# Re-phased software pipeline for the cross-attention, second layernorm and router phase on all engines, with output stores moved to the Activation queue

A Trainium2 kernel in raw Bass, reviewed for correctness before it was run.

## The reference

~~~python
import numpy as np
import jax
import jax.numpy as jnp
def _softmax(x, axis=-1):
    return jax.nn.softmax(x, axis=axis)
def _gelu(x):
    return jax.nn.gelu(x, approximate=True)
def _silu(x):
    return jax.nn.silu(x)
def _sigmoid(x):
    return jax.nn.sigmoid(x)
def _layernorm(x, axis=-1, eps=1e-05):
    m = jnp.mean(x, axis=axis, keepdims=True)
    v = jnp.var(x, axis=axis, keepdims=True)
    return (x - m) / jnp.sqrt(v + eps)
def _scatter_add(tgt, idx, src, axis=0):
    return tgt.at[idx].add(src)
def _segment_sum(src, seg, n):
    return jax.ops.segment_sum(src, seg, n)
kernel_name = 'mk_decoder_postln_d1_seqx_r8_d3d1ed'
def setup_inputs(seed: int=0):
    np.random.seed(seed)
    _w = jnp.asarray
    def _rec_inputs():
        import jax
        import jax.numpy as jnp
        _rk = jax.random.key(seed)
        x = 7.22e-05 + 1 * jax.random.normal(jax.random.fold_in(_rk, 1), (64, 64, 256), jnp.float32)
        _lenS = 64 - jax.random.randint(jax.random.fold_in(_rk, 7), (64,), 0, max(1, 64 // 4) + 1, jnp.int32)
        _lenS2 = 64 - jax.random.randint(jax.random.fold_in(_rk, 8), (64,), 0, max(1, 64 // 4) + 1, jnp.int32)
        _ctx_2048P = jax.random.normal(jax.random.fold_in(_rk, 11), (64, 16, 256), jnp.float32)
        _ctx_2048c = jax.random.dirichlet(jax.random.fold_in(_rk, 511), 0.3 * jnp.ones((16,), jnp.float32), (64, 64))
        _ctx_2048t = jnp.einsum('bsk,bkd->bsd', _ctx_2048c, _ctx_2048P)
        _ctx_2048t = _ctx_2048t * jax.lax.rsqrt(jnp.mean(jnp.square(_ctx_2048t)) + 1e-12) * 0.953939
        ctx_2048 = 4.13588e-05 + 0.999923 * (_ctx_2048t + 0.3 * jax.random.normal(jax.random.fold_in(_rk, 611), (64, 64, 256), jnp.float32))
        return (x, ctx_2048)
    x, ctx_2048 = _rec_inputs()
    def _L0_attn_setup():
        import jax, jax.numpy as jnp
        import numpy as np
        B, S, D, H = (2, 256, 256, 16)
        HD = D // H
        NEG = jnp.float32(-1000000000.0)
        key = jax.random.key(seed)
        ks = jax.random.split(key, 6)
        slopes = np.array([2 ** (-8.0 * (i + 1) / H) for i in range(H)], dtype=np.float32)
        return {'hidden_states': jax.random.normal(ks[0], (B, S, D), jnp.float32), 'qkv_w': jax.random.normal(ks[1], (3 * D, D), jnp.float32) * (1.0 / np.sqrt(D)), 'qkv_b': jax.random.normal(ks[2], (3 * D,), jnp.float32) * 0.01, 'out_w': jax.random.normal(ks[3], (D, D), jnp.float32) * (1.0 / np.sqrt(D)), 'out_b': jax.random.normal(ks[4], (D,), jnp.float32) * 0.01, 'alibi_slopes': jnp.asarray(slopes)}
    _L0_attn_all = _L0_attn_setup()
    _L0_attn_in = {k: v for k, v in _L0_attn_all.items() if k in ('qkv_w', 'qkv_b', 'out_w', 'out_b', 'alibi_slopes')}
    del _L0_attn_all
    def _L0_xattn_setup():
        import jax, jax.numpy as jnp
        import numpy as np
        B, S, DIM, HD = (4, 128, 256, 128)
        H = DIM // HD
        GN_EPS = 0.001
        def _decay_masks(n_heads, seq_len):
            gam = 1.0 - 2.0 ** (-5.0 - jnp.arange(n_heads, dtype=jnp.float32))
            idx = jnp.arange(seq_len, dtype=jnp.float32)
            expo = idx[None, :] - idx[:, None]
            D = jnp.where(expo[None, :, :] <= 0, gam[:, None, None] ** expo[None, :, :], 0.0)
            return D / jnp.sqrt(D.sum(axis=-1))[:, None, :]
        key = jax.random.key(seed)
        ks = jax.random.split(key, 8)
        x = jax.random.normal(ks[0], (B, S, DIM), dtype=jnp.float32)
        k = jax.random.normal(ks[1], (B, S, DIM), dtype=jnp.float32)
        v = jax.random.normal(ks[2], (B, S, DIM), dtype=jnp.float32)
        Wh = jax.random.normal(ks[3], (H, HD, HD), dtype=jnp.float32) / np.sqrt(HD)
        wg_w = jax.random.normal(ks[4], (DIM, DIM), dtype=jnp.float32) / np.sqrt(DIM)
        wo_w = jax.random.normal(ks[5], (DIM, DIM), dtype=jnp.float32) / np.sqrt(DIM)
        gn_gamma = jnp.ones((DIM,), dtype=jnp.float32)
        gn_beta = jnp.zeros((DIM,), dtype=jnp.float32)
        return {'x': x, 'k': k, 'v': v, 'Wh': Wh, 'wg_w': wg_w, 'wo_w': wo_w, 'gn_gamma': gn_gamma, 'gn_beta': gn_beta}
    _L0_xattn_all = _L0_xattn_setup()
    _L0_xattn_in = {k: v for k, v in _L0_xattn_all.items() if k in ('Wh', 'wg_w', 'wo_w', 'gn_gamma', 'gn_beta')}
    del _L0_xattn_all
    def _L0_ffn_setup():
        import jax, jax.numpy as jnp
        import numpy as np
        B, S, H = (2, 64, 256)
        E, I, K = (64, 176, 6)
        NS = 2
        SH_I = I * NS
        key = jax.random.key(seed)
        ks = jax.random.split(key, 6)
        s = 0.02
        return {'hidden_states': jax.random.normal(ks[0], (B, S, H), jnp.float32), 'gate_w': jax.random.normal(ks[1], (E, H), jnp.float32) * s, 'experts_w1': jax.random.normal(ks[2], (E, I, H), jnp.float32) * s, 'experts_w2': jax.random.normal(ks[3], (E, H, I), jnp.float32) * s, 'shared_gate_up': jax.random.normal(ks[4], (2 * SH_I, H), jnp.float32) * s, 'shared_down': jax.random.normal(ks[5], (H, SH_I), jnp.float32) * s}
    _L0_ffn_all = _L0_ffn_setup()
    _L0_ffn_in = {k: v for k, v in _L0_ffn_all.items() if k in ('gate_w', 'experts_w1', 'experts_w2', 'shared_gate_up', 'shared_down')}
    del _L0_ffn_all
    return {'x': x, 'ctx_2048': ctx_2048, 'L0_attn_qkv_w': _L0_attn_in['qkv_w'], 'L0_attn_qkv_b': _L0_attn_in['qkv_b'], 'L0_attn_out_w': _L0_attn_in['out_w'], 'L0_attn_out_b': _L0_attn_in['out_b'], 'L0_attn_alibi_slopes': _L0_attn_in['alibi_slopes'], 'L0_xattn_Wh': _L0_xattn_in['Wh'], 'L0_xattn_wg_w': _L0_xattn_in['wg_w'], 'L0_xattn_wo_w': _L0_xattn_in['wo_w'], 'L0_xattn_gn_gamma': _L0_xattn_in['gn_gamma'], 'L0_xattn_gn_beta': _L0_xattn_in['gn_beta'], 'L0_ffn_gate_w': _L0_ffn_in['gate_w'], 'L0_ffn_experts_w1': _L0_ffn_in['experts_w1'], 'L0_ffn_experts_w2': _L0_ffn_in['experts_w2'], 'L0_ffn_shared_gate_up': _L0_ffn_in['shared_gate_up'], 'L0_ffn_shared_down': _L0_ffn_in['shared_down']}
def reference(x, ctx_2048, L0_attn_qkv_w, L0_attn_qkv_b, L0_attn_out_w, L0_attn_out_b, L0_attn_alibi_slopes, L0_xattn_Wh, L0_xattn_wg_w, L0_xattn_wo_w, L0_xattn_gn_gamma, L0_xattn_gn_beta, L0_ffn_gate_w, L0_ffn_experts_w1, L0_ffn_experts_w2, L0_ffn_shared_gate_up, L0_ffn_shared_down):
    import jax
    import jax.numpy as jnp
    def _L0_attn_ref(hidden_states, qkv_w, qkv_b, out_w, out_b, alibi_slopes):
        import jax, jax.numpy as jnp
        import numpy as np
        B, S, D, H = (2, 256, 256, 16)
        HD = D // H
        NEG = jnp.float32(-1000000000.0)
        b, s, d = hidden_states.shape
        qkv = hidden_states @ qkv_w.T + qkv_b
        q, k, v = jnp.split(qkv, 3, axis=-1)
        q = q.reshape(b, s, H, HD)
        k = k.reshape(b, s, H, HD)
        v = v.reshape(b, s, H, HD)
        scale = 1.0 / np.sqrt(HD)
        scores = jnp.einsum('bqhd,bkhd->bhqk', q, k) * scale
        pos = jnp.arange(s)
        rel = (pos[None, :] - pos[:, None]).astype(jnp.float32)
        bias = alibi_slopes[:, None, None] * rel
        causal = pos[None, :] <= pos[:, None]
        scores = jnp.where(causal[None, None], scores + bias[None], NEG)
        attn = jax.nn.softmax(scores, axis=-1)
        out = jnp.einsum('bhqk,bkhd->bqhd', attn, v).reshape(b, s, d)
        out = out @ out_w.T + out_b
        return out
    def _L0_xattn_ref(x, k, v, Wh, wg_w, wo_w, gn_gamma, gn_beta):
        import jax, jax.numpy as jnp
        import numpy as np
        B, S, DIM, HD = (4, 128, 256, 128)
        H = DIM // HD
        GN_EPS = 0.001
        def _decay_masks(n_heads, seq_len):
            gam = 1.0 - 2.0 ** (-5.0 - jnp.arange(n_heads, dtype=jnp.float32))
            idx = jnp.arange(seq_len, dtype=jnp.float32)
            expo = idx[None, :] - idx[:, None]
            D = jnp.where(expo[None, :, :] <= 0, gam[:, None, None] ** expo[None, :, :], 0.0)
            return D / jnp.sqrt(D.sum(axis=-1))[:, None, :]
        b, s, dim = x.shape
        h, hd, _ = Wh.shape
        xh = x.reshape(b, s, h, hd)
        kh = k.reshape(b, s, h, hd)
        vh = v.reshape(b, s, h, hd)
        Q = jnp.einsum('bshd,hde->bshe', xh, Wh)
        K = jnp.einsum('bshd,hde->bshe', kh, Wh)
        V = jnp.einsum('bshd,hde->bshe', vh, Wh)
        scores = jnp.einsum('bshe,bthe->bhst', Q, K) / jnp.sqrt(jnp.float32(hd))
        Dn = _decay_masks(h, s)
        masked = scores * Dn[None, :, :, :]
        A = jnp.maximum(jnp.abs(masked.sum(axis=0)), 1.0)
        O = jnp.einsum('hst,bthe->bshe', A, V).reshape(b, s, dim)
        mu = O.mean(axis=-1, keepdims=True)
        var = O.var(axis=-1, keepdims=True)
        Y = (O - mu) / jnp.sqrt(var + GN_EPS) * gn_gamma + gn_beta
        W = jax.nn.relu(x @ wg_w)
        return W * Y @ wo_w
    def _L0_ffn_ref(hidden_states, gate_w, experts_w1, experts_w2, shared_gate_up, shared_down):
        import jax, jax.numpy as jnp
        import numpy as np
        B, S, H = (2, 64, 256)
        E, I, K = (64, 176, 6)
        NS = 2
        SH_I = I * NS
        orig_shape = hidden_states.shape
        x = hidden_states.reshape(-1, orig_shape[-1])
        router_logits = x @ gate_w.T
        probs = jax.nn.softmax(router_logits, axis=-1)
        topk_w, topk_idx = jax.lax.top_k(probs, K)
        topk_w = topk_w / jnp.sum(topk_w, axis=-1, keepdims=True)
        combine = jnp.sum(jax.nn.one_hot(topk_idx, E, dtype=x.dtype) * topk_w[..., None], axis=1)
        h = jax.nn.silu(jnp.einsum('th,eih->tei', x, experts_w1))
        y = jnp.einsum('tei,ehi->teh', h, experts_w2)
        routed_out = jnp.einsum('teh,te->th', y, combine)
        gu = x @ shared_gate_up.T
        g, u = jnp.split(gu, 2, axis=-1)
        shared_out = jax.nn.silu(g) * u @ shared_down.T
        return (routed_out + shared_out).reshape(orig_shape)
    x = _layernorm(x + _L0_attn_ref(x, L0_attn_qkv_w, L0_attn_qkv_b, L0_attn_out_w, L0_attn_out_b, L0_attn_alibi_slopes), axis=-1)
    x = _layernorm(x + _L0_xattn_ref(x, ctx_2048, ctx_2048, L0_xattn_Wh, L0_xattn_wg_w, L0_xattn_wo_w, L0_xattn_gn_gamma, L0_xattn_gn_beta), axis=-1)
    x = _layernorm(x + _L0_ffn_ref(x, L0_ffn_gate_w, L0_ffn_experts_w1, L0_ffn_experts_w2, L0_ffn_shared_gate_up, L0_ffn_shared_down), axis=-1)
    return x
_drawn_inputs = setup_inputs
def setup_inputs(seed=0):
    import zlib
    import numpy as np
    out = dict(_drawn_inputs(seed))
    spreads = {'L0_xattn_gn_gamma': (1.0, 0.2), 'L0_xattn_gn_beta': (0.0, 0.1)}
    factors = {'L0_attn_qkv_b': 4.73,
     'L0_attn_out_b': 6.032,
     'L0_ffn_gate_w': 3.251,
     'L0_ffn_experts_w1': 3.101,
     'L0_ffn_experts_w2': 3.077,
     'L0_ffn_shared_gate_up': 2.843,
     'L0_ffn_shared_down': 2.843}
    for name, (base, spread) in spreads.items():
        noise = np.random.default_rng([zlib.crc32(name.encode()), seed]).standard_normal(out[name].shape)
        drawn = base * np.exp(spread * noise) if base else spread * noise
        out[name] = jnp.asarray(drawn.astype(out[name].dtype))
    for name, factor in factors.items():
        out[name] = (out[name] * factor).astype(out[name].dtype)
    return out
~~~

## The kernel before

This version passed the check below.

Parts that the change does not touch are left out, as marked.

~~~python
from contextlib import ExitStack
import numpy as np
import concourse.bass as bass
from concourse import mybir
F32 = mybir.dt.float32
BF16 = mybir.dt.bfloat16
I32 = mybir.dt.int32
U32 = mybir.dt.uint32
ACT = mybir.ActivationFunctionType
ALU = mybir.AluOpType
AX = mybir.AxisListType.X
P = 128
B, S, D = 64, 64, 256
T = B * S
NT = T // P
H, HD = 16, 16
RH = 2
E, I, K = 64, 176, 6
IC = I // 2
SH = 2 * I
SC = SH // IC
BLOCKS = T * K // P + E
FILL = 4
BW = BLOCKS + 8
WS = 4
ROW = D + 2 * K
NOWHERE = 1 << 20
ORDER = [8 * m + 2 * (2 * g2 + g1) + par for g1 in range(2) for g2 in range(2) for m in range(2) for par in range(2)]
LN_EPS, GN_EPS = 1e-5, 1e-3
PER_TILE = {"pt_ready": 2, "pt_evac": 2}
CREDIT = 6
def decoder_layer(nc, a, out):
    listd = nc.dram_tensor("expert_rows", ((BLOCKS + 2 * FILL) * P, ROW), F32, kind="Internal").ap()
    yd = nc.dram_tensor("expert_results", (T * K, D), F32, kind="Internal").ap()
    with ExitStack() as ctx:
        def sb(name, shape, dt=F32):
            return ctx.enter_context(nc.sbuf_tensor(name, shape, dt))
        sems = {}
        def sem(name):
            if name not in sems:
                sems[name] = ctx.enter_context(nc.semaphore(name))
# ... lines 42 to 49 left out
        def credit(eng, *names):
            for name in names:
                eng.sem_inc(sem(name), CREDIT * PER_TILE.get(name, 1))
        def tiles(eng, lags, ways=2):
            deep = -(-max(l for l, _ in lags) // ways) * ways
            for s in range(deep):
# ... lines 56 to 91 left out
        consts = {}
        def const(name, src, shape, dt=F32):
            consts[name] = (sb("c_" + name, shape, dt), src)
            return consts[name][0]
# ... lines 96 to 147 left out
        for name in ("ln1", "gn", "ln2", "ln3"):
            for u in range(2):
                ln[name, u] = (sb(f"{name}_r{u}", [P, D]), sb(f"{name}_st{u}", [P, 6]), sb(f"{name}_mv{u}", [P, 2]),
                               sb(f"{name}_ve{u}", [P, 1]), sb(f"{name}_rs{u}", [P, 1]), sb(f"{name}_y{u}", [P, D]))
        for u in range(2):
            ln["ln3", 2 + u] = ln["gn", u]
        xb = [sb(f"xb{u}", [P, D]) for u in range(2)]
        cbt = [sb(f"cbt{u}", [P, 2, P]) for u in range(4)]
# ... lines 156 to 168 left out
        topi = [sb(f"topi{u}", [P, 8], U32) for u in range(2)]
        tope = sb("tope", [P, NT, K])
        ntop = [sb(f"ntop{u}", [P, 1]) for u in range(2)]
        wexp = [sb(f"wexp{u}", [P, K]) for u in range(2)]
        wsum = [sb(f"wsum{u}", [P, 1]) for u in range(2)]
        winv = [sb(f"winv{u}", [P, 1]) for u in range(2)]
        weights = sb("weights", [P, NT, K])
        hot = [sb(f"hot{u}", [P, K, E], BF16) for u in range(2)]
        rank = sb("rank", [P, NT, E])
        count = sb("count", [P, E])
        start = sb("start", [P, E])
# ... lines 180 to 218 left out
        psum = ctx.enter_context(nc.psum_tensor("psum", [P, 8, 512], F32))
# ... lines 220 to 227 left out
        ps_z, ps_w = bank(0), psum[:, 0, D:2 * D].rearrange("p (c n) -> p c n", c=2)
        ps_co, ps_ct, ps_cr, ps_lg, ps_x2t = [psum[:, i, 0:D] for i in (1, 6)], bank(2), psum[:, 3, 0:D], psum[:, 4, 0:E], bank(5)
        ps_before, ps_total = psum[:, 7, 0:E], psum[:, 7, E:2 * E]
        ps_g, ps_u = ([psum[0:IC, i, :].rearrange("p (c n) -> p c n", c=SC) for i in b] for b in ((0, 5), (1, 6)))
# ... lines 232 to 234 left out
        block = ctx.enter_context(nc.Block())
        def rows(t):
            return bass.ds(t * P, P)
        def slot(buf, t):
            names = "bcd"[:len(buf.shape) - 2]
            spaced = " ".join(names)
            return buf[:, bass.ds(t, 1)].rearrange(f"p a {spaced} -> p (a {names[0]}) {' '.join(names[1:])}")
        def load(eng, dst, src, name):
            eng.dma_start(dst, src).then_inc(sem(name), 16)
        def ld(name, k, u, n=1):
            return sem(f"{name}{u}"), 16 * n * (k + 1)
        def stored(name, k, u):
            return sem(f"{name}{u}"), 16 * (k + 1)
        def prime(eng, *names):
            for name in names:
                n = primed[0]
                primed[0] += 1
                eng.dma_start(junk[0:1, n:n + 1], a["ident"][0:1, n:n + 1]).then_inc(sem(name), 16)
        def two(stage):
            return lambda k, u: stage(2 * k + u // 2, u % 2)
        primed = [0]
# ... lines 256 to 259 left out
        def _(sp):
            for t_, src in consts.values():
                sp.dma_start(t_[:], src).then_inc(sem("consts"), 16)
            prime(sp, "out_st0", "out_st1", "out_st2", "out_st3")
            sp.wait_ge(sem("zeroed"), 4)
            def load_twice(dst, src, t, name):
                for copy in range(2):
                    for c in range(2):
                        sp.dma_start(dst[:, c, :, copy, :], src[c * P:(c + 1) * P, bass.ds(t * P, P)]
                                     .rearrange("p (b s) -> p b s", b=2)).then_inc(sem(name), 16)
            def load_a(k, u):
# ... lines 271 to 273 left out
                sp.wait_ge(*ev("xnb_done", t - 2))
                load(sp, xn[u][:], a["x"][rows(2 * k + u), :], f"xn_ld{u}")
            def fill(k, u):
                for i in range(2):
                    sp.dma_start(listd[bass.ds((2 * (2 * k + u) + i) * FILL * P, FILL * P), :]
                                 .rearrange("(h p) n -> p h n", p=P), zeros[:]).then_inc(sem("filled"), 16)
            tiles(sp, [(0, load_a), (0, fill)])
            sp.dma_start(listd[BLOCKS * P:(BLOCKS + FILL) * P, :].rearrange("(h p) n -> p h n", p=P), zeros[:])\
              .then_inc(sem("filled"), 16)
            def load_b(k, u):
                t = 4 * k + u
                sp.wait_ge(*ev("a_added", t - 4))
                load(sp, cbt[u][:], a["ctx_t"][:, bass.ds(t * P, P)].rearrange("(c p) n -> p c n", p=P), f"cbt_ld{u}")
            tiles(sp, [(0, load_b)], ways=4)
            def load_c(k, u):
                t = 4 * k + u
                sp.wait_ge(*ev("zw_ready", t - 4))
                load(sp, cn[u][:], a["ctx"][rows(t), :], f"cn_ld{u}")
            tiles(sp, [(0, load_c)], ways=4)
            sp.wait_ge(*ev("gu_ready", NT - 1))
            sp.wait_ge(*ev("x2t_kept", NT - 1))
            def load_weights(e, i):
                sp.dma_start(w1[:, i:i + 1, :].rearrange("p a (c n) -> p (a c) n", c=2),
# ... lines 297 to 309 left out
                    done = sp.value_load(first[0:1, bass.ds(e - WS + 1, 1)], min_val=0, max_val=BLOCKS)
                    sp.wait_ge(sem("w_ld"), 32 * e)
                    settle(sp)
                    sp.wait_ge(sem("y_ready"), done + CREDIT)
                    settle(sp)
                    load_weights(e, i)
            groups = sp.value_load(groups_n[0:1, 0:1], min_val=1, max_val=BLOCKS // 4)
            for u in range(4):
                sp.wait_ge(sem(f"y_out{u}"), (groups + 1) * 16)
                settle(sp)
            def load_e(k, u):
                t = 4 * k + u
                sp.wait_ge(*ev("ln3_sum", t - 4))
                load(sp, y6[u].rearrange("p k n -> p (k n)"),
                     yd.rearrange("(t k) n -> t (k n)", k=K)[rows(t), :], f"y6_ld{u}")
            def store_e(k, u):
                t = 4 * k + u
                sp.wait_ge(*ev("ln3_done", t))
                sp.dma_start(out[rows(t), :], ln["ln3", u][5][:]).then_inc(sem(f"out_st{u}"), 16)
            tiles(sp, [(0, load_e), (4, store_e)], ways=4)
            for u in range(4):
                sp.wait_ge(sem(f"out_st{u}"), 16 * (NT // 4 + 1))
        @block.tensor
        def _(pe):
            pe.wait_ge(sem("consts"), n_const)
            credit(pe, "s_half", "qk_ready", "v_ready", "s_ready", "pt_ready", "o_ready", "ot_ready", "r_ready",
                   "xbt_ready", "mxt_ready", "a_added", "zw_ready", "co_ready", "ct_ready",
                   "cr_ready", "x2t_ready", "lg_ready", "gu_ready", "rank_ready", "sd_ready",
                   "ux_ready", "h_ready", "ht_ready", "y_ready")
            for h in range(RH):
                m = pe.matmul(ps_ot[:, h, :], wht[:, h, :], wht[:, h, :], start=True, stop=True)
            m.then_inc(sem("m2_ready"), 1)
            pe.wait_ge(sem("m2_done"), 1)
            def project(k, u):
                t = 2 * k + u
                pe.wait_ge(*ld("xt_ld", k, u, 4))
                pe.wait_ge(*ev("q_evac", t - 1))
# ... lines 347 to 397 left out
            def attend(k, u):
# ... lines 399 to 407 left out
                q.then_inc(sem("o_ready"), 1)
            tiles(pe, [(0, project), (2, out_transpose), (1, prob_transpose), (2, out_project),
                       (0, scores), (1, attend)])
            pe.wait_ge(*ev("ln1_sum", NT - 1))
            def b_transpose(k, u):
                t = 2 * k + u
# ... lines 414 to 437 left out
            b_add_zero(True)
            tiles(pe, [(0, two(b_transpose)), (1, two(b_mix)), (2, b_scores)], ways=4)
            b_add_zero(False).then_inc(sem("a_summed"), 1)
            pe.wait_ge(sem("adiag_done"), 2)
# ... lines 442 to 444 left out
            pe.wait_ge(sem("abd_done"), 2)
            def c_z_gate(k, u):
                t = 4 * k + u
                pe.wait_ge(*ld("cn_ld", k, u))
                pe.wait_ge(*ev("z_evac", t - 1))
                pe.wait_ge(*ev("w_evac", t - 1))
                for h in range(RH):
                    q = pe.matmul(ps_z[:, h, :], cn[u][:, h * P:(h + 1) * P], abd[:, h, :], start=True, stop=True)
# ... lines 453 to 456 left out
                q.then_inc(sem("zw_ready"), 1)
            def c_out(k, u):
                t = 2 * k + u
                pe.wait_ge(*ev("z_evac", t))
                pe.wait_ge(*ev("gn_done", t - 2))
                for h in range(RH):
                    q = pe.matmul(ps_co[u][:, h * P:(h + 1) * P], zt[u][:, h, :], wh[:, h, :], start=True, stop=True)
                q.then_inc(sem("co_ready"), 1)
            def c_transpose(k, u):
                t = 2 * k + u
                pe.wait_ge(*ev("gn_done", t))
                pe.wait_ge(*ev("yt_done", t - 1))
                for c in range(2):
                    q = pe.transpose(ps_ct[:, c, :], ln["gn", u][5][:, c * P:(c + 1) * P], ident[:])
                q.then_inc(sem("ct_ready"), 1)
            def c_project(k, u):
                t = 2 * k + u
                pe.wait_ge(*ev("gt_done", t))
# ... lines 475 to 477 left out
                q.then_inc(sem("cr_ready"), 1)
            def x2_transpose(k, u):
                t = 2 * k + u
                pe.wait_ge(*ev("ln2_done", t))
                pe.wait_ge(*ev("x2t_evac", t - 1))
                for c in range(2):
                    q = pe.transpose(ps_x2t[:, c, :], ln["ln2", u][5][:, c * P:(c + 1) * P], ident[:])
                q.then_inc(sem("x2t_ready"), 1)
            def router(k, u):
                t = 2 * k + u
                pe.wait_ge(*ev("x2t_evac", t))
                pe.wait_ge(*ev("lg_evac", t - 1))
                for c in range(2):
                    q = pe.matmul(ps_lg, x2t[u][:, c, :], wgate[:, c, :], start=c == 0, stop=c == 1)
                q.then_inc(sem("lg_ready"), 1)
            def ranks(k, u):
                t = 2 * k + u
                pe.wait_ge(*ev("hot_done", t))
                pe.wait_ge(*ev("rank_read", t - 1))
                for ps, w in ((ps_before, tri), (ps_total, ones)):
                    for j in range(K):
                        q = pe.matmul(ps, w[:], hot[u][:, j, :], start=j == 0, stop=j == K - 1)
                q.then_inc(sem("rank_ready"), 1)
            tiles(pe, [(8, two(ranks)), (7, two(router)), (6, two(x2_transpose)), (4, two(c_project)),
                       (3, two(c_transpose)), (0, c_z_gate), (1, two(c_out))], ways=4)
            pe.wait_ge(*ev("x2t_kept", NT - 1))
            pe.wait_ge(sem("cum_done"), 1)
            pe.transpose(ps_lg_t, scan[:, 1, :], ident[:]).then_inc(sem("cum_t_ready"), 1)
            pe.wait_ge(sem("before_b_done"), 1)
            pe.matmul(ps_exp, scan[0:E, 2, :], before_b, start=True, stop=True).then_inc(sem("experts_ready"), 1)
            def shared_up(k, u):
                t = 2 * k + u
                pe.wait_ge(*ev("sh_done", t - 2))
                for g, ps in enumerate((ps_g[u], ps_u[u])):
                    for m in range(SC):
                        for c in range(2):
                            col = g * SH + m * IC
                            q = pe.matmul(ps[:, m, :], sgu[:, c, col:col + IC], slot(xtall, t)[:, c, :],
                                          start=c == 0, stop=c == 1)
                q.then_inc(sem("gu_ready"), 1)
            def shared_down(k, u):
# ... lines 519 to 523 left out
                q.then_inc(sem("sd_ready"), 1)
            tiles(pe, [(0, shared_up), (1, shared_down)])
            pe.wait_ge(sem("tables"), 1)
            def b_x_t(k, u):
# ... lines 528 to 564 left out
        def _(act):
            act.preload_act_table(ACT.Exp)
            act.wait_ge(sem("consts"), n_const)
            credit(act, "q_evac", "exp_done", "pt_evac", "ot_evac", "xbt_evac", "z_evac", "w_evac", "yt_done",
                   "x2t_evac", "x2_kept", "lg_evac", "wexp_done", "th_done", "row_x_done",
                   "silu_done", "y_evac")
            act.activation(bqs[:], bqk[:, 0:2], ACT.Copy, scale=float(HD) ** -0.5).then_inc(sem("bqs_done"), 1)
# ... lines 572 to 593 left out
            def ot_evac(k, u):
# ... lines 595 to 599 left out
                q.then_inc(sem("ot_evac"), 1)
            tiles(act, [(1, exps), (0, q_evac), (2, ot_evac), (1, pt_evac)])
            def xbt_evac(k, u):
                t = 2 * k + u
                act.wait_ge(*ev("xbt_ready", t))
                act.activation(slot(xtall, t), ps_bt, ACT.Copy).then_inc(sem("xbt_evac"), 1)
            tiles(act, [(0, xbt_evac)])
            def z_evac(k, u):
                t = 2 * k + u
                act.wait_ge(*ev("zw_ready", t))
                act.wait_ge(*ev("co_ready", t - 2))
                act.activation(zt[u][:], ps_z, ACT.Copy).then_inc(sem("z_evac"), 1)
            def w_evac(k, u):
                t = 4 * k + u
                act.wait_ge(*ev("zw_ready", t))
                act.wait_ge(*ev("gt_done", t - 4))
                act.activation(wt[u][:, :, :], ps_w, ACT.Relu).then_inc(sem("w_evac"), 1)
            def scale_shift(k, u):
                t = 2 * k + u
                act.wait_ge(*ev("ct_ready", t))
# ... lines 620 to 623 left out
                q.then_inc(sem("yt_done"), 1)
            def x2t_evac(k, u):
                t = 2 * k + u
                act.wait_ge(*ev("x2t_ready", t))
                act.wait_ge(*ev("lg_ready", t - 2))
                act.wait_ge(*ev("x2t_kept", t - 2))
                act.activation(x2t[u][:], ps_x2t, ACT.Copy).then_inc(sem("x2t_evac"), 1)
            def lg_evac(k, u):
                t = 2 * k + u
                act.wait_ge(*ev("lg_ready", t))
                act.wait_ge(*ev("topi_done", t - 2))
                act.activation(lg[u][:], ps_lg, ACT.Copy).then_inc(sem("lg_evac"), 1)
            def keep_x2(k, u):
                t = 2 * k + u
                act.wait_ge(*ev("ln2_done", t))
                act.activation(slot(xall, t), ln["ln2", u][5][:], ACT.Copy).then_inc(sem("x2_kept"), 1)
            def w_exp(k, u):
                t = 2 * k + u
                act.wait_ge(*ev("ntop_done", t))
                act.wait_ge(*ev("weights_done", t - 2))
                act.activation(wexp[u][:], top[u][:, 0:K], ACT.Exp, bias=ntop[u][:],
                               accum_out=wsum[u][:]).then_inc(sem("wexp_done"), 1)
            tiles(act, [(8, two(w_exp)), (7, two(lg_evac)), (6, two(x2t_evac)), (5, two(keep_x2)),
                        (3, two(scale_shift)), (0, two(z_evac)), (0, w_evac)], ways=4)
            def row_x(k, u):
                t = 2 * k + u
                act.wait_ge(*ev("x2_kept", t))
                act.wait_ge(*ev("scattered", t - 2))
                act.activation(row[u][:, 0:D], slot(xall, t), ACT.Copy).then_inc(sem("row_x_done"), 1)
            def th_g(k, u):
                t = 2 * k + u
                act.wait_ge(*ev("gu_ready", t))
                act.wait_ge(*ev("sg_done", t - 2))
                act.activation(th[u], ps_g[u], ACT.Tanh, scale=0.5).then_inc(sem("th_done"), 1)
            tiles(act, [(0, row_x), (0, th_g)])
            act.preload_act_table(ACT.Silu)
            act.wait_ge(sem("tables"), 1)
            act.wait_ge(*ev("scattered", NT - 1))
            act.wait_ge(*ev("sh_done", NT - 1))
            act.wait_ge(*ev("x2t_kept", NT - 1))
            def load_rows(k, u):
                n = 4 * k + u
                act.wait_ge(*ev("ux_ready", n - 4))
                act.wait_ge(*ev("uplace_done", n - 4))
                settle(act)
                act.dma_start(ur[:, u, :], listd[bass.ds(n * P, P), :]).then_inc(sem(f"ur_ld{u}"), 16)
            def silu(k, u):
                n = 4 * k + u
                act.wait_ge(*ev("h_ready", n))
                act.wait_ge(*ev("ht_ready", n - 2))
                act.activation(uh[:, u % 2, :], ps_uh[u % 2][:, 0:I], ACT.Silu).then_inc(sem("silu_done"), 1)
            def y_evac(k, u):
                n = 4 * k + u
                act.wait_ge(*ev("y_ready", n))
                act.wait_ge(sem(f"y_out{u}"), 16 * (k + 1))
                act.activation(uy[:, u, :], ps_uy[u % 2][:, 0:D], ACT.Copy).then_inc(sem("y_evac"), 1)
            blocks(act, [(8, y_evac), (4, silu), (0, load_rows)])
        @block.gpsimd
        def _(pool):
            pool.memset(eps[:, 0:1], LN_EPS).then_inc(sem("pool_const"), 1)
            pool.memset(eps[:, 1:2], GN_EPS).then_inc(sem("pool_const"), 1)
            pool.memset(mhalf[:], -0.5).then_inc(sem("pool_const"), 1)
            for h in range(4):
                pool.dma_start(junk[0:1, 12 + h:13 + h], a["ident"][0:1, h:h + 1]).then_inc(sem(f"y_out{h}"), 16)
            pool.wait_ge(sem("consts"), n_const)
            pool.wait_ge(sem("pool_const"), 3)
            credit(pool, "xnb_done", "rsum_done", "ln1_rstd", "gn_rstd", "ln2_rstd", "ln3_rstd", "scattered",
                   "ln1_var", "gn_var", "ln2_var", "ln3_var", "x2t_kept")
            def rstd(name, col, ways=2):
                def stage(k, u):
                    t = ways * k + u
                    _, _, mv, ve, rs, _ = ln[name, u]
                    pool.wait_ge(*ev(name + "_mv", t))
                    pool.tensor_tensor(ve[:], mv[:, 1:2], eps[:, col:col + 1], ALU.add).then_inc(sem(name + "_var"), 1)
                    pool.wait_ge(*ev(name + "_var", t))
                    pool.wait_ge(*ev(name + "_done", t - ways))
                    pool.tensor_tensor(rs[:], ve[:], mhalf[:], ALU.pow).then_inc(sem(name + "_rstd"), 1)
                return stage
            def add_bias(k, u):
                t = 2 * k + u
                pool.wait_ge(*ld("xn_ld", k, u))
                pool.wait_ge(*ev("ln1_sum", t - 2))
                pool.tensor_tensor(xnb[u][:], xn[u][:], bout[:], ALU.add).then_inc(sem("xnb_done"), 1)
            tiles(pool, [(0, add_bias), (2, rstd("ln1", 0))])
            def keep_x2t(k, u):
                t = 2 * k + u
                pool.wait_ge(*ev("x2t_evac", t))
                pool.tensor_copy(slot(xtall, t), x2t[u][:]).then_inc(sem("x2t_kept"), 1)
            tiles(pool, [(6, keep_x2t), (4, rstd("ln2", 0)), (1, rstd("gn", 1))])
            pool.wait_ge(sem("filled"), 16 * (2 * NT + 1))
            def scatter(k, u):
                t = 2 * k + u
                pool.wait_ge(*ev("row_x_done", t))
                pool.wait_ge(*ev("dest_done", t))
                settle(pool)
                for j in range(K):
                    pool.indirect_dma_start(listd, bass.IndirectOffsetOnAxis(ap=dest[u][:, j:j + 1], axis=0),
                                            row[u][:], None).then_inc(sem(f"scatter{u}"), 16)
            def scatter_end(k, u):
                pool.wait_ge(sem(f"scatter{u}"), 16 * K * (k + 1))
                pool.sem_inc(sem("scattered"), 1)
            tiles(pool, [(0, scatter), (1, scatter_end)])
            pool.wait_ge(sem("tables"), 1)
            def scatter_result(k, u):
# ... lines 728 to 733 left out
            blocks(pool, [(8, scatter_result)])
            tiles(pool, [(0, rstd("ln3", 0, 4))], ways=4)
        @block.vector
        def _(dve):
# ... lines 738 to 741 left out
            credit(dve, "k_evac", "v_evac", "s_read", "max_done", "centred", "rinv_done", "o_norm", "ln1_sum",
                   "ln1_stat", "ln1_mv", "ln1_done", "mxt_evac", "gn_stat", "gn_mv", "gn_done", "gt_done",
                   "ln2_sum", "ln2_stat", "ln2_mv", "ln2_done", "top_done", "topi_done", "tope_done",
                   "ntop_done", "hot_done", "winv_done", "weights_done", "rank_read", "hot_s_done", "pick_done",
                   "destf_done", "dest_done", "sg_done", "sh_done", "xsh_done", "xb_done", "ux_evac", "ht_evac",
                   "udest_done", "uplace_done", "uplaces_done", "ln3_sum", "ln3_stat", "ln3_mv",
                   "ln3_done")
            dve.tensor_copy(tri[:], tri_f[:]).then_inc(sem("zeroed"), 1)
            for h in range(H):
                q = dve.scalar_tensor_tensor(bias[:, h, :], rel[:], slopes[:, h:h + 1], causal[:], ALU.mult, ALU.add)
            q.then_inc(sem("bias_done"), 1)
            dve.memset(count[:], 0.0).then_inc(sem("bias_done"), 1)
            dve.wait_ge(sem("bias_done"), 2)
            dve.wait_ge(sem("zeroed"), 4)
            def norm_stats(name, t, u, src, ways=2):
                _, st, mv, _, _, _ = ln[name, u]
                dve.bn_stats(st[:], src).then_inc(sem(name + "_stat"), 1)
                dve.wait_ge(*ev(name + "_stat", t))
                dve.wait_ge(*ev(name + "_done", t - ways))
                settle(dve)
                dve.bn_aggr(mv[:], st[:]).then_inc(sem(name + "_mv"), 1)
            def norm_apply(name, t, u, src, dst=None):
                _, _, mv, _, rs, y = ln[name, u]
                dve.wait_ge(*ev(name + "_rstd", t))
                dve.tensor_scalar(y[:] if dst is None else dst, src, mv[:, 0:1], rs[:, 0:1], ALU.subtract, ALU.mult)\
                   .then_inc(sem(name + "_done"), 1)
            def o_norm(k, u):
                t = 2 * k + u
                dve.wait_ge(*ev("rsum_done", t))
                dve.reciprocal(rinv[u][:], rsum[u][:]).then_inc(sem("rinv_done"), 1)
                dve.wait_ge(*ev("rinv_done", t))
                dve.wait_ge(*ev("o_ready", t))
# ... lines 774 to 791 left out
            def residual1(k, u):
                t = 2 * k + u
                r = ln["ln1", u][0]
                dve.wait_ge(*ev("r_ready", t))
                dve.wait_ge(*ev("xnb_done", t))
                dve.tensor_tensor(r[:], ps_r, xnb[u][:], ALU.add).then_inc(sem("ln1_sum"), 1)
                dve.wait_ge(*ev("ln1_sum", t))
                norm_stats("ln1", t, u, r[:])
            def softmax(k, u):
                t = 2 * k + u
# ... lines 802 to 814 left out
            def apply1(k, u):
                t = 2 * k + u
                norm_apply("ln1", t, u, ln["ln1", u][0][:], slot(xall, t))
            tiles(dve, [(2, o_norm), (0, kv_evac), (1, row_sums), (2, residual1), (0, softmax), (2, apply1)])
            def copy_x1(k, u):
                t = 2 * k + u
# ... lines 821 to 823 left out
            def mxt_evac(k, u):
# ... lines 825 to 827 left out
                dve.tensor_copy(mxt[u][:], ps_bm).then_inc(sem("mxt_evac"), 1)
            tiles(dve, [(0, copy_x1), (2, mxt_evac)])
            dve.wait_ge(sem("a_summed"), 1)
            for b in range(2):
                half_ = slice(b * S, (b + 1) * S)
                dve.tensor_copy(adiag[half_, :, :], ps_a[half_, :, half_]).then_inc(sem("adiag_done"), 1)
            dve.wait_ge(sem("ad_ready"), 1)
            dve.tensor_tensor(araw[:], ps_ad, decay[:], ALU.mult).then_inc(sem("araw_done"), 1)
            dve.wait_ge(sem("araw_done"), 1)
            dve.tensor_scalar(afloor[:], araw[:], 1.0, None, ALU.max).then_inc(sem("araw_done"), 1)
            dve.wait_ge(sem("araw_done"), 2)
            for b in range(2):
                half_ = slice(b * S, (b + 1) * S)
                dve.scalar_tensor_tensor(abd[half_, :, half_], araw[half_, :, :], -1.0, afloor[half_, :, :],
                                         ALU.mult, ALU.max)\
                   .then_inc(sem("abd_done"), 1)
            def group_norm(k, u):
                t = 2 * k + u
                dve.wait_ge(*ev("co_ready", t))
                norm_stats("gn", t, u, ps_co[u])
            def group_apply(k, u):
                t = 2 * k + u
                dve.wait_ge(*ev("ct_ready", t - 2))
                norm_apply("gn", t, u, ps_co[u])
            def gated(k, u):
                t = 4 * k + u
                dve.wait_ge(*ev("yt_done", t))
                dve.wait_ge(*ev("w_evac", t))
                dve.wait_ge(*ev("cr_ready", t - 2))
                dve.tensor_tensor(gt[u % 2][:], yt[u % 2][:], wt[u][:, :, :], ALU.mult).then_inc(sem("gt_done"), 1)
            def residual2(k, u):
                t = 2 * k + u
                r = ln["ln2", u][0]
                dve.wait_ge(*ev("cr_ready", t))
                dve.wait_ge(*ev("ln2_done", t - 2))
                dve.tensor_tensor(r[:], ps_cr, slot(xall, t), ALU.add).then_inc(sem("ln2_sum"), 1)
                dve.wait_ge(*ev("ln2_sum", t))
                norm_stats("ln2", t, u, r[:])
            def apply2(k, u):
                t = 2 * k + u
                dve.wait_ge(*ev("x2_kept", t - 2))
                dve.wait_ge(*ev("x2t_ready", t - 2))
                norm_apply("ln2", t, u, ln["ln2", u][0][:])
            def top6(k, u):
                t = 2 * k + u
                dve.wait_ge(*ev("lg_evac", t))
                dve.wait_ge(*ev("wexp_done", t - 2))
                settle(dve)
                dve.max(top[u][:], lg[u][:]).then_inc(sem("top_done"), 1)
                dve.wait_ge(*ev("top_done", t))
                settle(dve)
                dve.max_index(topi[u][:], top[u][:], lg[u][:]).then_inc(sem("topi_done"), 1)
                dve.tensor_scalar(ntop[u][:], top[u][:, 0:1], -1.0, None, ALU.mult).then_inc(sem("ntop_done"), 1)
                dve.wait_ge(*ev("topi_done", t))
                dve.tensor_copy(slot(tope, t), topi[u][:, 0:K]).then_inc(sem("tope_done"), 1)
                dve.wait_ge(*ev("tope_done", t))
                dve.wait_ge(*ev("rank_ready", t - 2))
                dve.tensor_tensor(hot[u][:], iota_e[:].unsqueeze(1).to_broadcast([P, K, E]),
                                  slot(tope, t).unsqueeze(2).to_broadcast([P, K, E]), ALU.is_equal)\
                   .then_inc(sem("hot_done"), 1)
            def gate_weights(k, u):
                t = 2 * k + u
                dve.wait_ge(*ev("wexp_done", t))
                dve.reciprocal(winv[u][:], wsum[u][:]).then_inc(sem("winv_done"), 1)
                dve.wait_ge(*ev("winv_done", t))
                dve.tensor_scalar(weights[:, bass.ds(t, 1), :].rearrange("p a k -> p (a k)"), wexp[u][:],
                                  winv[u][:, 0:1], None, ALU.mult).then_inc(sem("weights_done"), 1)
            def token_ranks(k, u):
                t = 2 * k + u
                dve.wait_ge(*ev("rank_ready", t))
                dve.wait_ge(*ev("rank_read", t - 1))
                dve.tensor_tensor(slot(rank, t), ps_before, count[:], ALU.add)
                dve.tensor_tensor(count[:], ps_total, count[:], ALU.add).then_inc(sem("rank_read"), 1)
            tiles(dve, [(8, two(token_ranks)), (5, two(apply2)), (2, two(group_apply)), (7, two(top6)),
                        (8, two(gate_weights)), (4, two(residual2)), (3, gated), (1, two(group_norm))], ways=4)
            dve.wait_ge(*ev("rank_read", NT - 1))
            steps = [0]
            def done(q):
                steps[0] += 1
                q.then_inc(sem("tab"), 1)
                dve.wait_ge(sem("tab"), steps[0])
            done(dve.memset(scan[:, 2, :], 1.0))
            done(dve.memset(start[:, 0:1], 0.0))
            done(dve.memset(first[:, 0:1], 0))
            done(dve.tensor_scalar(blocks_i[:, 0, :], count[:], float(P - 1), None, ALU.add))
            done(dve.tensor_scalar(blocks_i[:, 1, :], blocks_i[:, 0, :], P.bit_length() - 1, None, ALU.arith_shift_right))
            done(dve.tensor_copy(scan[:, 0, :], blocks_i[:, 1, :]))
            dve.tensor_tensor_scan(scan[:, 1, :], scan[:, 2, :], scan[:, 0, :], 0.0, ALU.mult, ALU.add)\
               .then_inc(sem("cum_done"), 1)
            dve.wait_ge(sem("cum_done"), 1)
# ... lines 918 to 961 left out
            def add_shared(k, u):
# ... lines 963 to 965 left out
                dve.tensor_tensor(slot(xall, t), ps_sd, slot(xall, t), ALU.add).then_inc(sem("xsh_done"), 1)
            tiles(dve, [(0, destinations), (0, shared_gate), (1, add_shared)])
            dve.wait_ge(*ev("x2t_kept", NT - 1))
            def place_mul(k, u, group):
                n = 4 * k + u
# ... lines 971 to 999 left out
            def combine(k, u):
                if u % 2:
                    return
                pair_ = [(4 * k + u + v, u + v, ln["ln3", u + v][0]) for v in range(2)]
                for j in range(K):
                    for v, (t, b, r) in enumerate(pair_):
                        if j == 0:
                            dve.wait_ge(*ld("y6_ld", k, b))
                            dve.wait_ge(*ev("ln3_done", t - 4))
                        else:
                            dve.wait_ge(sem(f"e_chain{v}"), (K - 1) * (2 * k + u // 2) + j)
# ... lines 1011 to 1014 left out
                for v, (t, b, r) in enumerate(pair_):
                    dve.wait_ge(*ev("ln3_sum", t))
                    norm_stats("ln3", t, u + v, r[:], 4)
            def apply3(k, u):
                t = 4 * k + u
                dve.wait_ge(*stored("out_st", k, u))
                norm_apply("ln3", t, u, ln["ln3", u][0][:])
            tiles(dve, [(0, combine), (2, apply3)], ways=4)
def _shape_constants():
    p = np.arange(P)
# ... lines 1025 to 1030 left out
    dec_t = np.tile(dec.transpose(2, 0, 1), (2, 1, 1))
    tok = np.arange(NT)[None, :, None] * P + p[:, None, None]
    return {
        "ident": np.eye(P),
# ... lines 1035 to 1045 left out
def kernel(x, ctx_2048, L0_attn_qkv_w, L0_attn_qkv_b, L0_attn_out_w, L0_attn_out_b, L0_attn_alibi_slopes,
# ... lines 1047 to 1049 left out
    from concourse.bass_utils import run_bass_kernel_spmd
    rows = np.asarray(x).reshape(T, D)
    ctx = np.asarray(ctx_2048).reshape(T, D)
    qkv_b = np.asarray(L0_attn_qkv_b)
    dims = (np.array(ORDER)[:, None] * HD + np.arange(HD)).reshape(-1)
    qkv_rows = np.concatenate([np.arange(2 * D), 2 * D + dims])
    arrays = {
        "x": rows, "x_t": rows.T, "ctx": ctx, "ctx_t": ctx.T,
        "wqkv_t": np.asarray(L0_attn_qkv_w)[qkv_rows].T,
        "b_qk": qkv_b[:2 * D].reshape(4, P).T, "b_v": qkv_b[2 * D + dims].reshape(2, P).T,
# ... lines 1060 to 1075 left out
    aps = {n: nc.dram_tensor("in_" + n, v.shape, F32, kind="ExternalInput").ap() for n, v in arrays.items()}
    out = nc.dram_tensor("out_rows", (T, D), F32, kind="ExternalOutput").ap()
# ... lines 1078 to 1081 left out
~~~

## The change

The change lowers stall time in the middle phase. Long dependent chains on the Vector engine (norm statistics, top-6, gate weights) are split into separate stages, so other tiles' work sits between a producer and its own-semaphore wait. Lags and stage order on the Tensor, Scalar, Vector and GpSimd engines are shifted to match. The final output stores move from the SP queue to the Activation queue, so SP only prefetches expert results.

~~~diff
--- before.py
+++ after.py
@@ -321,15 +321,9 @@
                 t = 4 * k + u
                 sp.wait_ge(*ev("ln3_sum", t - 4))
                 load(sp, y6[u].rearrange("p k n -> p (k n)"),
                      yd.rearrange("(t k) n -> t (k n)", k=K)[rows(t), :], f"y6_ld{u}")
-            def store_e(k, u):
-                t = 4 * k + u
-                sp.wait_ge(*ev("ln3_done", t))
-                sp.dma_start(out[rows(t), :], ln["ln3", u][5][:]).then_inc(sem(f"out_st{u}"), 16)
-            tiles(sp, [(0, load_e), (4, store_e)], ways=4)
-            for u in range(4):
-                sp.wait_ge(sem(f"out_st{u}"), 16 * (NT // 4 + 1))
+            tiles(sp, [(0, load_e)], ways=4)
         @block.tensor
         def _(pe):
             pe.wait_ge(sem("consts"), n_const)
             credit(pe, "s_half", "qk_ready", "v_ready", "s_ready", "pt_ready", "o_ready", "ot_ready", "r_ready",
@@ -497,10 +491,10 @@
                 for ps, w in ((ps_before, tri), (ps_total, ones)):
                     for j in range(K):
                         q = pe.matmul(ps, w[:], hot[u][:, j, :], start=j == 0, stop=j == K - 1)
                 q.then_inc(sem("rank_ready"), 1)
-            tiles(pe, [(8, two(ranks)), (7, two(router)), (6, two(x2_transpose)), (4, two(c_project)),
-                       (3, two(c_transpose)), (0, c_z_gate), (1, two(c_out))], ways=4)
+            tiles(pe, [(9, two(ranks)), (8, two(router)), (7, two(x2_transpose)), (0, c_z_gate), (1, two(c_out)),
+                       (3, two(c_transpose)), (4, two(c_project))], ways=4)
             pe.wait_ge(*ev("x2t_kept", NT - 1))
             pe.wait_ge(sem("cum_done"), 1)
             pe.transpose(ps_lg_t, scan[:, 1, :], ident[:]).then_inc(sem("cum_t_ready"), 1)
             pe.wait_ge(sem("before_b_done"), 1)
@@ -642,10 +636,10 @@
                 act.wait_ge(*ev("ntop_done", t))
                 act.wait_ge(*ev("weights_done", t - 2))
                 act.activation(wexp[u][:], top[u][:, 0:K], ACT.Exp, bias=ntop[u][:],
                                accum_out=wsum[u][:]).then_inc(sem("wexp_done"), 1)
-            tiles(act, [(8, two(w_exp)), (7, two(lg_evac)), (6, two(x2t_evac)), (5, two(keep_x2)),
-                        (3, two(scale_shift)), (0, two(z_evac)), (0, w_evac)], ways=4)
+            tiles(act, [(9, two(w_exp)), (8, two(lg_evac)), (7, two(x2t_evac)), (0, two(z_evac)), (0, w_evac),
+                        (3, two(scale_shift)), (6, two(keep_x2))], ways=4)
             def row_x(k, u):
                 t = 2 * k + u
                 act.wait_ge(*ev("x2_kept", t))
                 act.wait_ge(*ev("scattered", t - 2))
@@ -677,8 +671,15 @@
                 act.wait_ge(*ev("y_ready", n))
                 act.wait_ge(sem(f"y_out{u}"), 16 * (k + 1))
                 act.activation(uy[:, u, :], ps_uy[u % 2][:, 0:D], ACT.Copy).then_inc(sem("y_evac"), 1)
             blocks(act, [(8, y_evac), (4, silu), (0, load_rows)])
+            def store_e(k, u):
+                t = 4 * k + u
+                act.wait_ge(*ev("ln3_done", t))
+                act.dma_start(out[rows(t), :], ln["ln3", u][5][:]).then_inc(sem(f"out_st{u}"), 16)
+            tiles(act, [(0, store_e)], ways=4)
+            for u in range(4):
+                act.wait_ge(sem(f"out_st{u}"), 16 * (NT // 4 + 1))
         @block.gpsimd
         def _(pool):
             pool.memset(eps[:, 0:1], LN_EPS).then_inc(sem("pool_const"), 1)
             pool.memset(eps[:, 1:2], GN_EPS).then_inc(sem("pool_const"), 1)
@@ -708,9 +709,9 @@
             def keep_x2t(k, u):
                 t = 2 * k + u
                 pool.wait_ge(*ev("x2t_evac", t))
                 pool.tensor_copy(slot(xtall, t), x2t[u][:]).then_inc(sem("x2t_kept"), 1)
-            tiles(pool, [(6, keep_x2t), (4, rstd("ln2", 0)), (1, rstd("gn", 1))])
+            tiles(pool, [(5, rstd("ln2", 0)), (7, keep_x2t), (1, rstd("gn", 1))])
             pool.wait_ge(sem("filled"), 16 * (2 * NT + 1))
             def scatter(k, u):
                 t = 2 * k + u
                 pool.wait_ge(*ev("row_x_done", t))
@@ -753,10 +754,14 @@
             dve.memset(count[:], 0.0).then_inc(sem("bias_done"), 1)
             dve.wait_ge(sem("bias_done"), 2)
             dve.wait_ge(sem("zeroed"), 4)
             def norm_stats(name, t, u, src, ways=2):
+                norm_sums(name, t, u, src)
+                norm_mean(name, t, u, ways)
+            def norm_sums(name, t, u, src):
+                dve.bn_stats(ln[name, u][1][:], src).then_inc(sem(name + "_stat"), 1)
+            def norm_mean(name, t, u, ways=2):
                 _, st, mv, _, _, _ = ln[name, u]
-                dve.bn_stats(st[:], src).then_inc(sem(name + "_stat"), 1)
                 dve.wait_ge(*ev(name + "_stat", t))
                 dve.wait_ge(*ev(name + "_done", t - ways))
                 settle(dve)
                 dve.bn_aggr(mv[:], st[:]).then_inc(sem(name + "_mv"), 1)
@@ -840,12 +845,15 @@
                 half_ = slice(b * S, (b + 1) * S)
                 dve.scalar_tensor_tensor(abd[half_, :, half_], araw[half_, :, :], -1.0, afloor[half_, :, :],
                                          ALU.mult, ALU.max)\
                    .then_inc(sem("abd_done"), 1)
-            def group_norm(k, u):
+            def group_sums(k, u):
                 t = 2 * k + u
                 dve.wait_ge(*ev("co_ready", t))
-                norm_stats("gn", t, u, ps_co[u])
+                dve.wait_ge(*ev("gn_mv", t - 2))
+                norm_sums("gn", t, u, ps_co[u])
+            def group_mean(k, u):
+                norm_mean("gn", 2 * k + u, u)
             def group_apply(k, u):
                 t = 2 * k + u
                 dve.wait_ge(*ev("ct_ready", t - 2))
                 norm_apply("gn", t, u, ps_co[u])
@@ -860,10 +868,15 @@
                 r = ln["ln2", u][0]
                 dve.wait_ge(*ev("cr_ready", t))
                 dve.wait_ge(*ev("ln2_done", t - 2))
                 dve.tensor_tensor(r[:], ps_cr, slot(xall, t), ALU.add).then_inc(sem("ln2_sum"), 1)
+            def sums2(k, u):
+                t = 2 * k + u
                 dve.wait_ge(*ev("ln2_sum", t))
-                norm_stats("ln2", t, u, r[:])
+                dve.wait_ge(*ev("ln2_mv", t - 2))
+                norm_sums("ln2", t, u, ln["ln2", u][0][:])
+            def mean2(k, u):
+                norm_mean("ln2", 2 * k + u, u)
             def apply2(k, u):
                 t = 2 * k + u
                 dve.wait_ge(*ev("x2_kept", t - 2))
                 dve.wait_ge(*ev("x2t_ready", t - 2))
@@ -873,23 +886,31 @@
                 dve.wait_ge(*ev("lg_evac", t))
                 dve.wait_ge(*ev("wexp_done", t - 2))
                 settle(dve)
                 dve.max(top[u][:], lg[u][:]).then_inc(sem("top_done"), 1)
+            def top6_index(k, u):
+                t = 2 * k + u
                 dve.wait_ge(*ev("top_done", t))
                 settle(dve)
                 dve.max_index(topi[u][:], top[u][:], lg[u][:]).then_inc(sem("topi_done"), 1)
                 dve.tensor_scalar(ntop[u][:], top[u][:, 0:1], -1.0, None, ALU.mult).then_inc(sem("ntop_done"), 1)
+            def top6_float(k, u):
+                t = 2 * k + u
                 dve.wait_ge(*ev("topi_done", t))
                 dve.tensor_copy(slot(tope, t), topi[u][:, 0:K]).then_inc(sem("tope_done"), 1)
+            def one_hot(k, u):
+                t = 2 * k + u
                 dve.wait_ge(*ev("tope_done", t))
                 dve.wait_ge(*ev("rank_ready", t - 2))
                 dve.tensor_tensor(hot[u][:], iota_e[:].unsqueeze(1).to_broadcast([P, K, E]),
                                   slot(tope, t).unsqueeze(2).to_broadcast([P, K, E]), ALU.is_equal)\
                    .then_inc(sem("hot_done"), 1)
-            def gate_weights(k, u):
+            def weight_sum(k, u):
                 t = 2 * k + u
                 dve.wait_ge(*ev("wexp_done", t))
                 dve.reciprocal(winv[u][:], wsum[u][:]).then_inc(sem("winv_done"), 1)
+            def gate_weights(k, u):
+                t = 2 * k + u
                 dve.wait_ge(*ev("winv_done", t))
                 dve.tensor_scalar(weights[:, bass.ds(t, 1), :].rearrange("p a k -> p (a k)"), wexp[u][:],
                                   winv[u][:, 0:1], None, ALU.mult).then_inc(sem("weights_done"), 1)
             def token_ranks(k, u):
@@ -897,10 +918,12 @@
                 dve.wait_ge(*ev("rank_ready", t))
                 dve.wait_ge(*ev("rank_read", t - 1))
                 dve.tensor_tensor(slot(rank, t), ps_before, count[:], ALU.add)
                 dve.tensor_tensor(count[:], ps_total, count[:], ALU.add).then_inc(sem("rank_read"), 1)
-            tiles(dve, [(8, two(token_ranks)), (5, two(apply2)), (2, two(group_apply)), (7, two(top6)),
-                        (8, two(gate_weights)), (4, two(residual2)), (3, gated), (1, two(group_norm))], ways=4)
+            tiles(dve, [(5, two(residual2)), (2, two(group_apply)), (5, two(sums2)), (8, two(top6)),
+                        (9, two(token_ranks)), (5, two(mean2)), (8, two(top6_index)), (9, two(weight_sum)),
+                        (6, two(apply2)), (8, two(top6_float)), (9, two(gate_weights)), (8, two(one_hot)),
+                        (1, two(group_sums)), (3, gated), (1, two(group_mean))], ways=4)
             dve.wait_ge(*ev("rank_read", NT - 1))
             steps = [0]
             def done(q):
                 steps[0] += 1
~~~

## The check

The check is the build for the chip, then a run in the instruction-level simulator with its race detector on. The run must end, and the outputs must be finite and agree with the reference within bounds. The ways it can end:

A. it passes
B. a data race: two accesses to the same memory (SBUF, PSUM or DRAM) that nothing orders, a PSUM bank conflict among them
C. a semaphore race: a wait that different increments can meet, or an increment or clear that is not ordered with a wait and can change what the wait sees
D. deadlock or hang: instructions wait on each other for ever, whether the build finds the cycle, the simulator stops, or the run times out
E. NaN or inf turns up in an output or on the way
F. wrong values: finite, but they differ from the reference by more than the check allows
G. a read of memory that was never written or still holds another tile's data, or an access out of bounds
H. the build refuses the kernel: no space, an operand or instruction that the hardware rules do not allow, or a check of the builder such as low-precision accumulation
I. the chip stops the program with an error

## The review, before the run

Method: tile `t` of a stage with lag `l` runs at step `t+l`. Within a step, each engine follows its list order.

**Deadlock (new lags).**
- PE mostly needs the previous step. `ranks` (9) needs `hot_done` (8), and `router` (8) needs `x2t_evac` (7). `x2_transpose` (7) needs `ln2_done` (6), `c_out` (1) needs `z_evac` (0), `c_transpose` (3) needs `gn_done` (2), and `c_project` (4) needs `gt_done` (3).
- The exception is the reuse of `ps_cr`. `residual2` moved from lag 4 to 5, so `c_project(t)` should need `residual2(t-1)` in the same step; that wait is in omitted lines. `residual2` is first in the DVE list and needs only step s-1 events (`cr_ready`, `ln2_done` t-2). `c_project` is last on PE. There is no cycle, even if the hidden wait names `ln2_mv`.
- ACT `keep_x2` (6) needs `apply2` (6) in the same step. It is last on ACT, and `apply2` needs `ln2_rstd` from pool step s-1. DVE's later `gated` needs `yt_done`, which ACT issues before `keep_x2`.
- Same-step DVE waits on ACT or PE (`lg_evac`, `wexp_done`, `rank_ready`, `co_ready`, `yt_done`) all reach back only to step s-1.
- Pool needs DVE `mean2` and `group_mean` and ACT `x2t_evac` of the same step. DVE needs pool only from s-1.

**Semaphore counts.** Each split stage still increments once per tile. All names, including `gn_mv`, `ln2_mv`, `winv_done` and `tope_done`, remain in the credit lists. The deepest look-back is `t-4`, and a credit of 6 covers it.

**SBUF reuse.**
- `st`: `group_sums` and `sums2` wait for `gn_mv`/`ln2_mv` t-2 before overwriting it.
- `mv`: `norm_mean` waits for `_done` t-2, which follows `_rstd` t-2 and so both readers.
- `r` of ln2: `residual2` waits for `ln2_done` t-2, and `sums2` waits for `ln2_sum` t.
- `top`, `ntop`: `top6` waits for `wexp_done` t-2. That follows `ntop_done` t-2, so the `max_index` read is covered too.
- `topi`: `one_hot(t-2)` waits for `tope_done` two steps earlier.
- `lg`: ACT waits for `topi_done` t-2.
- `wexp`, `wsum`, `winv`: `w_exp` waits for `weights_done` t-2, and DVE then waits for `wexp_done`.
- `hot` is guarded by `rank_ready` t-2, `gt` by `cr_ready` t-2, and `x2t` by `lg_ready` and `x2t_kept` t-2.
- Same-engine RAW: the Trainium skill's VectorE page says program order alone is insufficient. Every split pair keeps its own wait (`top_done`, `topi_done`, `tope_done`, `winv_done`, `gn_stat`, `ln2_sum`, `ln2_stat`).

**PSUM.** Banks 0 (z/w), 1 and 6 (co), 2, 3, 4, 5 and 7 are separate. Apart from that of `ps_cr`, each PE rewrite waits for its reader: `z_evac`/`w_evac` t-1, `gn_done` t-2, `yt_done` t-1, `lg_evac` t-1, `x2t_evac` t-1, `rank_read` t-1. Reuse by `shared_up` is still behind `x2t_kept` NT-1 and `cum_done`.

**Output stores.**
- `out_stu` gets 16 from the SP prime, then 16 per ACT store, eight times. The final wait is 16*(32/4+1) = 144, which matches.
- The first ACT store follows `ln3_done`, and DVE raised that only after `out_st >= 16`. Increments from the two queues therefore cannot mix below a wait.
- `apply3` at trip k needs 16*(k+1), so the `y` tile is stored before reuse.
- ACT reaches the stores only after its `blocks` loop. `y_out`, and hence the first `load_e`, needs nothing later from ACT.
- `load_e` still waits for `ln3_sum` t-4, so dropping the interleaved store removes no guard on `y6`.

**Numerics and shapes.** Operands and arithmetic are unchanged. `ln1` and `ln3` still go through `norm_stats`, in the same instruction order and with `ways` passed through.

**Least trusted place.** `group_sums` and `sums2` now put two waits before `bn_stats` with no `settle`, whereas `bn_aggr` and `max` use `settle` after two waits. The body of `settle` is not shown, so a builder limit cannot be excluded. However, `tensor_tensor` and `activation` take two or three waits without it. The depth of 12 in `tiles` also relies on hidden prologue code, but that code rounds generally.

A 82%, B 4%, C 2%, D 5%, E 1%, F 1%, G 1%, H 4%, I 0%

Forecast: A

## The result

The version passed the check.

## Which parts matter

Each of these was run through the same check:

- the change without its part at lines 325 to 502 (from `def store_e(k, u):`) of the kernel before: failed with a data race ("RaceCondition: Single-core race (core 0) / WRITE(out_rows) without proper synchronization with prior op WRITE(out_rows) that updates out_st0 to 32, but this WRITE only waited on out_st0 >= 16. Both are SDMA packets (numbered per (queue, engine) ring, over the whole run, in the order their producers registered them): prior is packets on HWDGE queue of Activation (qActDynamicHW) engines 0,1,2,3,4,5,6,7,8,9,10,11,12,13,14,15 (#224 on engine 0); current is packets on HWDGE queue of SP (qSPDynamicHW) engines 0,1,2,3,4,5,6,7,8,9,10,11,12,13,14,15 (#452 on engi")
- the change without its part at lines 646 to 681 (from `tiles(act, [(8, two(w_exp)), (7, two(lg_evac)), (6, two(x2t_evac)), (5`) of the kernel before: deadlocked ("DeadlockException: Deadlock detected! / simulate(): machine quiescent with 7 timeline(s) still parked — deadlock: /   core 0 I-1172: parked on SemWait { wait: SyncWait { sync_type: semaphore, id: 175, ant_name: Some("z_evac"), wait_mode: sem_ge_imm, wait_value: Some(12), wait_reg: None }, receive_overhead_ns: 12 }")

## Why

**What the runs decide.** The full change passed. Two versions with one part left out failed, and each points at a coupling the change had to keep.

In what follows a step is one tile of the phase, tile t of a stage with lag l runs at step t+l, and each engine follows its list within a step. The body of `tiles` is partly left out, so this is inferred.

**1. The lag of `keep_x2` against `apply2`.** The new Vector list has `(6, two(apply2))`, so `ln2_done` for tile 0 comes at DVE step 6. The new ACT list has `(6, two(keep_x2))`, placed last, so ACT first asks for it at step 6, after that step's `scale_shift`, `z_evac` and `w_evac`. At DVE step 6, `apply2(0)` needs `ln2_rstd(0)` from pool step 5. The stages ahead of it in that step need PE and pool work of step 5 and Vector work issued before them. The wait therefore ends.

The run without the ACT part kept the old list, `(5, two(keep_x2))` ahead of `(3, two(scale_shift))`. In code order:
- ACT step 5 has `keep_x2(0)`, then `scale_shift(2)`, then `z_evac(5)`.
- DVE step 5 has `gated(2)`; DVE step 6 has `apply2(0)`.

ACT stops at `keep_x2(0)`, waiting for `ln2_done(0)` from `apply2(0)`. DVE stops earlier, at `gated(2)`, waiting for `yt_done(2)` from `scale_shift(2)`, which stands behind `keep_x2(0)`. That is the cycle.

The printed park, `z_evac` with `wait_value: Some(12)`, fits a bystander. If `ev` adds the credit of 6, then 12 means tile 5. The first PE wait for that is `c_z_gate(6)`, through `pe.wait_ge(*ev("z_evac", t - 1))`. The message prints one of seven timelines, so the cycle itself comes from the code.

The lag matters more than the position. Lag 5 in last place would also close a cycle: `keep_x2(2)` at ACT step 7 would wait for `apply2(2)` at DVE step 8. That stands behind `top6(0)`, which needs `lg_evac(0)` of ACT step 8 (not run).

**2. One queue stores the output.** The run without the SP and PE part left `store_e` on SP as well as on ACT. The detector reported two writes of `out_rows`: an Activation packet that takes `out_st0` to 32, and an SP packet that had waited only for 16. The value 16 is the prime, which `apply3` waits for at k = 0.

In the full change only ACT stores. Each `out_st{u}` gets 16 from the prime and 16 from each of 8 stores, which is 144 and equals `16 * (NT // 4 + 1)`. `dve.wait_ge(*stored("out_st", k, u))` keeps `y` until its previous store has landed.

**3. Split statistics.** `dve.wait_ge(*ev("ln2_mv", t - 2))` guards `st`. The same order also follows from `residual2`'s wait for `ln2_done` t-2, so this line may be redundant (not run). The split producer and consumer pairs keep their own waits: `gn_stat`, `ln2_sum`, `ln2_stat`, `top_done`, `topi_done`, `tope_done` and `winv_done`.

**What is not settled.** The first failing run reached the output stores with the old PE list beside the new ACT, DVE and pool lists. The PE reorder was therefore not needed to get that far, and nothing shows what it is worth in time. The second run also had no store on any queue, but it stopped before that could matter. The pool and Vector parts were not left out singly.

## On a chip

A pass in the simulator gives one timing, so it leaves open the speed the new order was written for; nothing shown measures it on a chip. The Trainium skill's VectorE page says that program order on that engine does not make a read after write safe, and the split stages keep a semaphore wait for each such pair that is printed.

## The review in hindsight

The forecast was right, and two steps carried it. The line on `keep_x2` put ACT's lag 6 against `apply2`'s lag 6. It also noted that "DVE's later `gated` needs `yt_done`, which ACT issues before `keep_x2`". That is the coupling that closed into a deadlock when the old ACT list was run. The count of `out_st`, with its remark that increments from two queues cannot mix below a wait, concerns the semaphore named in the race found when SP kept its stores, though the remark was about the SP prime and the ACT stores.

One real flaw lies in the ranking. The review named the missing `settle` before `bn_stats` as the place to trust least, but the build accepted it. The tight place visible in the code was the DVE-to-ACT edge within one step at `keep_x2`, which one step less of lag turns into a cycle. The check itself was made; it deserved the top place.

The review also presented the `gn_mv` and `ln2_mv` waits as the guard of `st` without noting that `group_apply` and `residual2` already order those accesses through `gn_rstd` and `ln2_done`.

## What to carry to other kernels

When a stage of a software pipeline gets a later lag on one engine, recompute the lag of every consumer on the other engines, and look at what stands behind that consumer in its own list. A consumer one step early can block the very stage its producer's engine is waiting for. When a store moves to another queue, confirm that the old queue no longer issues it and recount its semaphore, prime included. The parked wait that a deadlock message prints may belong to a bystander, so trace it back to the cycle.
